# A change to a kernel

A Trainium2 kernel in Tile for eight cores. Each change is traced through the code before it is run; then its result is given, and at the end why.

## The inputs

From the reference program:

~~~python
kernel_name = 'mk_recurrent_d1_jaxref_r8_9c4b99'
~~~

The reference program's inputs, by name, type and shape, before any split over the cores:

~~~text
L0_attn_u: bfloat16 [2, 1024, 512]
L0_attn_Lambda_ri: bfloat16 [64, 2]
L0_attn_p_ri: bfloat16 [64, 2]
L0_attn_q_ri: bfloat16 [64, 2]
L0_attn_Vc_ri: bfloat16 [64, 64, 2]
L0_attn_Ct_ri: bfloat16 [1, 64, 2]
L0_attn_Bp: bfloat16 [64, 1]
L0_attn_D: bfloat16 [1]
L0_attn_log_step: bfloat16 [1]
L0_ffn_w1: bfloat16 [1376, 512]
L0_ffn_w3: bfloat16 [1376, 512]
L0_ffn_w2: bfloat16 [512, 1376]
L0_ffn_lora_A1: bfloat16 [16, 512]
L0_ffn_lora_B1: bfloat16 [1376, 16]
L0_ffn_lora_A3: bfloat16 [16, 512]
L0_ffn_lora_B3: bfloat16 [1376, 16]
L0_ffn_lora_A2: bfloat16 [16, 1376]
L0_ffn_lora_B2: bfloat16 [512, 16]
~~~

## The kernel

This version passes the check below.

~~~python
import contextlib
import math
import ml_dtypes
import numpy as np
import concourse.bass as bass
import concourse.tile as tile
from concourse import mybir
from concourse.libnrt import (
    PhysicalAddress,
    get_dma_mask_from_physical,
    logical_to_physical_core_id,
)
F32 = mybir.dt.float32
BF16 = mybir.dt.bfloat16
ALU = mybir.AluOpType
ACTF = mybir.ActivationFunctionType
AX = mybir.AxisListType
ENG = mybir.EngineType
DIM, HID, R, NST, L = 512, 1376, 16, 64, 512
U32 = mybir.dt.uint32
SEG = 172
NWARM = 9
GROUP = [list(range(8))]
def input_shard_spec():
    return {"L0_attn_u": ("core_a", ("core_b", "hbm"), None)}
NF = L // 8
W_CS, W_CR, W_TW = 2 * NF, 1, 16
def _tables():
    j = np.arange(NF)
    rows = []
    for rk in range(8):
        f = 16 * rk + j % 16
        l = 128 * (j // 16) + f
        c, sn = np.cos(np.pi * l / L), np.sin(np.pi * l / L)
        cr = c[:, None]
        c = np.where(l == L // 2, 0.0, c)
        cs = np.repeat(np.concatenate([c, sn])[None], NST, axis=0)
        u = np.arange(4)[None, ::-1]
        w = np.exp(1j * np.pi * l / L)[:, None] * np.exp(2j * np.pi * l[:, None] * u / L) / L
        wre = np.stack([w.real, -w.imag], axis=-1)
        wim = np.stack([w.imag, w.real], axis=-1)
        tw = np.concatenate([wre, wim], axis=1).reshape(NF, W_TW)
        ph = 2 * np.pi * f[:, None] * np.arange(128)[None, ::-1] / 128
        rows.append(np.concatenate([cs, cr, tw, np.cos(ph), -np.sin(ph)], axis=1))
    return np.ascontiguousarray(np.concatenate(rows, axis=0).astype(np.float32))
def kernel(tc: tile.TileContext, ins: dict, outs: list) -> None:
    nc = tc.nc
    V, S, G, PE = nc.vector, nc.scalar, nc.gpsimd, nc.tensor
    x_d = ins["L0_attn_u"][0]
    out_d = outs[0].rearrange("b t d -> (b t) d")
    w1, w3, w2 = ins["L0_ffn_w1"], ins["L0_ffn_w3"], ins["L0_ffn_w2"]
    eye = np.eye(128)
    tab_d = nc.inline_tensor(_tables(), name="tab_r")
    id_d = nc.inline_tensor(
        np.concatenate([eye, eye[::-1]], axis=1).astype(ml_dtypes.bfloat16), name="tab_id"
    )
    kpad = nc.dram_tensor("kpad", [1, 128 + L], BF16)
    with (
        tc.sbuf_pool(name="keep", bufs=1) as kp,
        tc.sbuf_pool(name="work", bufs=3) as wk,
        tc.psum_pool(name="ph", bufs=2) as ph,
        tc.psum_pool(name="po", bufs=1) as po,
        tc.psum_pool(name="pt", bufs=2) as pt,
    ):
        def dap(t, off, ap):
            v = t[tuple([slice(0, 1)] + [slice(None)] * (len(t.shape) - 1))]
            return bass.AP(tensor=v.tensor, offset=v.offset + off, ap=ap)
        x = kp.tile([128, 2, DIM], BF16, name="x")
        idj = kp.tile([128, 256], BF16, name="idj")
        ident = idj[:, 0:128]
        x1 = [kp.tile([128, 8, 256], BF16, name=f"x1_{t}") for t in range(2)]
        x1.append(kp.tile([128, 4, 256], BF16, name="x1_2"))
        x3 = [kp.tile([128, 8, 256], BF16, name=f"x3_{t}") for t in range(2)]
        x3.append(kp.tile([128, 4, 256], BF16, name="x3_2"))
        xr = kp.tile([128, 4, 256], BF16, name="xr")
        x2 = kp.tile([128, 17, 348], BF16, name="x2")
        aa = kp.tile([128, DIM], BF16, name="aa")
        bs = [kp.tile([32, 4, 2, 4, R], BF16, name=f"bs{i}") for i in range(2)]
        bl = [kp.tile([44, 8, R], BF16, name=f"bl{i}") for i in range(2)]
        bb = kp.tile([32, 5, 4, 2, 2, 32], BF16, name="bb")
        br = kp.tile([64, 8, 2, 2, 32], BF16, name="br")
        b2 = kp.tile([128, 4, R], BF16, name="b2")
        prm = kp.tile([NST, 4, 2], BF16, name="prm")
        vc = kp.tile([NST, NST, 2], BF16, name="vc")
        bp = kp.tile([NST, NST], BF16, name="bp")
        ls = kp.tile([NST, 1], BF16, name="ls")
        dsk = kp.tile([1, 1], BF16, name="dsk")
        tabs = kp.tile([NST, W_CS + W_CR + W_TW + 256], F32, name="tabs")
        kp32 = kp.tile([128, 4], F32, name="kp32")
        kall = kp.tile([128, 8, 4], F32, name="kall")
        def ldw(eng, xt, w, t):
            for n in range(2):
                for a2 in range(2):
                    p = 64 * n + 32 * a2
                    if t < 2:
                        src = dap(w, (2 * t + n) * DIM + 256 * a2,
                                  [[4 * DIM, 32], [SEG * DIM, 8], [1, 256]])
                    else:
                        src = dap(w, (SEG * n + 128) * DIM + 256 * a2,
                                  [[DIM, 32], [2 * SEG * DIM, 4], [1, 256]])
                    eng.dma_start(out=xt[p : p + 32], in_=src)
        def late(i):
            G.dma_start(
                out=bl[i][:], in_=dap(ins[LB[i]], 128 * R, [[R, 44], [SEG * R, 8], [1, R]])
            )
        LB = ("L0_ffn_lora_B1", "L0_ffn_lora_B3")
        mh = kp.tile([128, 1], F32, name="mh")
        zer = kp.tile([128, 1], F32, name="zer")
        wz = kp.tile([128, 512], BF16, name="wz")
        zro = kp.tile([1, 128], BF16, name="zro")
        xn = kp.tile([128, 2, DIM], BF16, name="xn")
        xnT = [kp.tile([128, 4, 256], BF16, name=f"xnT{i}") for i in range(2)]
        xnS = kp.tile([128, 4, 256], BF16, name="xnS")
        low = kp.tile([128, 256], BF16, name="low")
        lowt = kp.tile([128, 256], F32, name="lowt")
        mk2 = kp.tile([128, 2], F32, name="mk2")
        aT = kp.tile([128, 4, 128], BF16, name="aT")
        bT = kp.tile([128, 2, 6, 128], BF16, name="bT")
        gT = kp.tile([128, 6, 2, 256], BF16, name="gT")
        y1 = [kp.tile([128, 4, 4, 32, 2], BF16, name=f"y1_{t}") for t in range(5)]
        y3 = [kp.tile([128, 4, 4, 32, 2], BF16, name=f"y3_{t}") for t in range(5)]
        yr = kp.tile([128, 4, 4, 32, 2], BF16, name="yr")
        y2f = kp.tile([128, 2, 2, 17, 32, 2], BF16, name="y2f")
        y2b = kp.tile([128, 3, 17, 32], BF16, name="y2b")
        b2x = kp.tile([128, 4, 4, 32], BF16, name="b2x")
        b2T = kp.tile([128, DIM], BF16, name="b2T")
        s_sb = kp.tile([128, L], BF16, name="s_sb")
        s_s1 = kp.tile([128, L], BF16, name="s_s1")
        low2 = kp.tile([128, 256], BF16, name="low2")
        opp = po.tile([128, 2, 2, 256], F32, name="opp")
        ops = [opp[:, t].rearrange("p a b -> p (a b)") for t in range(2)]
        pieces = [(0, 0, 256), (0, 256, 512), (1, 0, 256), (1, 256, 512)]
        res = [kp.tile([128, 8, c1 - c0], BF16, name=f"res{i}") for i, (t, c0, c1) in enumerate(pieces)]
        hl = [slice(0, 64), slice(64, 128)]
        sends = [(0, hl[0]), (0, hl[1]), (1, slice(0, 128)), (2, slice(0, 128)), (3, hl[0]), (3, hl[1])]
        shared = [r[:] for r in res]
        stack = contextlib.ExitStack()
        cc = stack.enter_context(
            tc.collective(replica_groups=GROUP, shared_outs=shared + [kall[:]], sems=len(sends) + 1)
        )
        order = tc.manual_schedule()
        order.__enter__()
        nc.sync.dma_start(out=x[:, 0, :], in_=x_d[0:128, :])
        S.dma_start(out=x[:, 1, :], in_=x_d[128:256, :])
        nc.sync.dma_start(out=idj[:], in_=id_d[:, :])
        V.memset(zer[:], 0.0)
        V.memset(wz[:], 0.0)
        V.memset(mh[:], -0.5)
        V.memset(mk2[:], 0.0)
        for i in range(2):
            for n in range(2):
                V.memset(mk2[64 * n + 32 * i : 64 * n + 32 * i + 32, i : i + 1], 2.0)
        V.memset(aa[0:64], 0.0)
        V.memset(bb[:], 0.0)
        SY = nc.sync
        for i, nm in enumerate(("L0_ffn_lora_A1", "L0_ffn_lora_A3")):
            SY.dma_start(out=aa[32 * i : 32 * i + R, :], in_=ins[nm][:, :])
        for i in range(2):
            SY.dma_start(
                out=bs[i][:].rearrange("j a n t r -> j (a n) (t r)"),
                in_=dap(ins[LB[i]], 0, [[4 * R, 32], [SEG * R, 8], [1, 4 * R]]),
            )
        ldw(SY, x1[0], w1, 0)
        ldw(SY, x3[0], w3, 0)
        ldw(SY, x1[1], w1, 1)
        SY.dma_start(out=dsk[:], in_=dap(ins["L0_attn_D"], 0, [[1, 1], [1, 1]]))
        ldw(SY, x3[1], w3, 1)
        def ldp(i, nm):
            G.dma_start(out=prm[:, i, :], in_=dap(ins["L0_attn_" + nm], 0, [[2, NST], [1, 2]]))
        G.dma_start(out=bp[:], in_=dap(ins["L0_attn_Bp"], 0, [[0, NST], [1, NST]]))
        G.dma_start(out=vc[:], in_=ins["L0_attn_Vc_ri"][:, :, :])
        ldp(1, "p_ri")
        ldp(2, "Ct_ri")
        S.activation(out=zro[:], in_=wz[0:1, 0:128], func=ACTF.Silu)
        pid = S.partition_id()
        S.copy(out=aa[64:128], in_=aa[0:64])
        S.copy(out=bT[:, :, 5], in_=wz[:, 0:256].rearrange("p (i c) -> p i c", i=2))
        S.copy(out=x2[:, 0:16, 344:348], in_=wz[:, 0:64].rearrange("p (a d) -> p a d", d=4))
        def ld2(a):
            SY.dma_start(
                out=x2[32 * a : 32 * a + 32, 0:16, 0:344],
                in_=w2[:, 344 * a : 344 * (a + 1)].rearrange("(b j) o -> j b o", j=32),
            )
        ld2(0)
        ldw(SY, x1[2], w1, 2)
        ld2(1)
        ldw(SY, x3[2], w3, 2)
        ld2(2)
        ld2(3)
        def warm(k, n):
            for i in range(k):
                PE.matmul(ops[0][:, 0:n], lhsT=wz[:, 0:128], rhs=wz[:, 0:n], start=True, stop=True)
        warm(8, 512)
        def mk_aT():
            ap = ph.tile([128, 4, 128], BF16, name="hp")
            for k in range(4):
                for n in range(2):
                    PE.transpose(ap[64 * n : 64 * n + 64, k, :], aa[:, 4 * n + k : DIM : 8], ident)
            S.copy(out=aT[:], in_=ap[:])
        def mk_bT():
            tp = opp[:, 0, 0].bitcast(BF16).rearrange("p (g c) -> p g c", g=4)
            for g in range(4):
                for a in range(4):
                    PE.transpose(
                        tp[:, g, 32 * a : 32 * a + 32],
                        bb[:, g, a].rearrange("j n i r -> j (n i r)"), idj[0:32, 0:32],
                    )
            def evac():
                for i in range(2):
                    S.mul(out=bT[:, i, 0:4], in_=tp, mul=mk2[:, i : i + 1])
            return evac
        mk_aT()
        mvs, rss, ves = [], [], []
        for t in range(2):
            mvs.append(wk.tile([128, 2], F32, name="mv"))
            rss.append(wk.tile([128, 1], F32, name="rs"))
            ves.append(wk.tile([128, 1], F32, name="ve"))
        def stats(t):
            st = wk.tile([128, 6], F32, name="st")
            V.bn_stats(out=st[:], in_=x[:, t, :])
            return st
        def rstd(t, st):
            V.bn_aggr(out=mvs[t][:], in_=st[:])
            V.tensor_scalar_add(out=ves[t][:], in0=mvs[t][:, 1:2], scalar1=1e-5)
            G.tensor_tensor(out=rss[t][:], in0=ves[t][:], in1=mh[:], op=ALU.pow)
        def norm(t):
            V.tensor_scalar(
                out=xn[:, t, :], in0=x[:, t, :], scalar1=mvs[t][:, 0:1], scalar2=rss[t][:],
                op0=ALU.subtract, op1=ALU.mult,
            )
        def flip(y, xt):
            V.transpose(
                y[:].rearrange("p q a j e -> p q a (j e)").bitcast(U32),
                xt.bitcast(U32).rearrange("p a (i q) -> p q a i", q=4),
            )
        def fl(y, xs, u):
            flip(y[u], xs[u // 2][:, slice(u % 2, 8, 2) if u < 4 else slice(0, 4), :])
        rstd(0, stats(0))
        ldp(3, "q_ri")
        st1 = stats(1)
        norm(0)
        rstd(1, st1)
        for i in range(2):
            for n in range(2):
                V.tensor_copy(
                    out=bb[:, 0:4, :, n, i, 0:R],
                    in_=bs[i][:].rearrange("j a v (h n) r -> j n (v h) a r", n=2)[:, n],
                )
        norm(1)
        s4 = S4(nc, kp, pt, prm, vc, bp, ls, dsk, tabs, kpad, idj[:, 128:256])
        s4.vb()
        fl(y1, x1, 0)
        ldp(0, "Lambda_ri")
        G.dma_start(out=ls[:], in_=dap(ins["L0_attn_log_step"], 0, [[0, NST], [1, 1]]))
        T2 = [slice(0, 128), slice(128, 256)]
        FT = slice(0, 256)
        tps = []
        for t in range(2):
            for h in range(2):
                pool, nm = (ph, "hp") if t and h else (pt, "tp")
                tp = pool.tile([128, 4, 128], BF16, name=nm)
                tps.append(tp)
                for k in range(4):
                    for n in range(2):
                        PE.transpose(
                            tp[64 * n : 64 * n + 64, k, :], xn[:, t, 4 * h + k : DIM : 8], ident
                        )
            if t == 0:
                for h in range(2):
                    S.copy(out=xnT[h][:, :, T2[t]], in_=tps[2 * t + h][:])
                S.dma_start(out=tabs[:], in_=tab_d[bass.ds(pid * NF, NF), :])
                bTe = mk_bT()
            else:
                S.copy(out=xnT[0][:, :, T2[1]], in_=tps[2][:])
                V.tensor_copy(out=xnT[1][:, :, T2[1]], in_=tps[3][:])
        bTe()
        fl(y3, x3, 0)
        s4.params()
        def mk_bT2():
            tp = pt.tile([128, 128], BF16, name="tp")
            for a in range(4):
                PE.transpose(
                    tp[:, 32 * a : 32 * a + 32],
                    bb[:, 4, a].rearrange("j n i r -> j (n i r)"), idj[0:32, 0:32],
                )
            for i in range(2):
                S.mul(out=bT[:, i, 4], in_=tp[:], mul=mk2[:, i : i + 1])
        def mk_bT3():
            tr = pt.tile([128, 128], BF16, name="tp")
            for m in range(8):
                PE.transpose(
                    tr[:, 16 * m : 16 * m + 12],
                    br[32:44, m].rearrange("j n i r -> j (n i r)"), idj[32:44, 32:44],
                )
            for i in range(2):
                S.mul(
                    out=bT[:, i, 5].rearrange("p (m j) -> p m j", j=16)[:, :, 0:12],
                    in_=tr[:].rearrange("p (m j) -> p m j", j=16)[:, :, 0:12],
                    mul=mk2[:, i : i + 1],
                )
        def mk_low():
            lps = [pt.tile([128, 256], F32, name="tp") for n in range(2)]
            for k in range(4):
                for n in range(2):
                    q = slice(64 * n, 64 * n + 64)
                    PE.matmul(
                        lps[n][:], lhsT=aT[q, k, :], rhs=xnT[n][q, k, :], start=k == 0, stop=k == 3,
                        tile_position=(64 * n, 0),
                    )
            S.copy(out=lowt[:], in_=lps[0][:])
            return lambda: V.tensor_tensor(out=low[:], in0=lps[1][:], in1=lowt[:], op=ALU.add)
        def main(hp, y, i, ts=FT, st=None):
            st = i == 0 if st is None else st
            for k in range(8):
                for n in range(2):
                    q = slice(64 * n, 64 * n + 64)
                    PE.matmul(
                        hp[:, n, i, ts], lhsT=y[q, k // 2, :, :, k % 2].rearrange("p a j -> p (a j)"),
                        rhs=xnT[k // 4][q, k % 4, ts], start=k == 0 and st, stop=False, tile_position=(64 * n, 0),
                        skip_group_check=True,
                    )
        def lora(hp, g, n, i, m, ts):
            p = slice(64 * n, 64 * n + 64)
            PE.matmul(
                hp[:, n, m, ts], lhsT=bT[p, i, 2 * (g % 2) + g // 2 if g < 4 else g, :], rhs=low[p, ts], start=False, stop=True,
                tile_position=(64 * n, 0), skip_group_check=True,
            )
        def acts(hp, u, ts, e):
            sg = wk.tile([128, 2, 256], BF16, name="sg")
            h3 = wk.tile([128, 2, 256], BF16, name="h3")
            if u < 5:
                S.activation(out=sg[:, :, ts], in_=hp[:, :, 0, ts], func=ACTF.Silu)
                S.copy(out=h3[:, :, ts], in_=hp[:, :, 1, ts])
                return lambda: e.tensor_tensor(
                    out=gT[:, u, :, ts], in0=h3[:, :, ts], in1=sg[:, :, ts], op=ALU.mult
                )
            S.activation(out=sg[:, 0, ts], in_=hp[:, 0, 0, ts], func=ACTF.Silu)
            S.copy(out=h3[:, 0, ts], in_=hp[:, 1, 0, ts])
            return lambda: e.tensor_tensor(
                out=gT[:, 5, 0, ts], in0=h3[:, 0, ts], in1=sg[:, 0, ts], op=ALU.mult
            )
        hps = {}
        def loras_mm(u, ts=FT):
            hp = hps[u]
            if u < 5:
                for i in range(2):
                    for n in range(2):
                        lora(hp, u, n, i, i, ts)
            else:
                for n in range(2):
                    lora(hp, u, n, n, 0, ts)
        def loras(u, ts=FT, e=V):
            loras_mm(u, ts)
            return acts(hps[u], u, ts, e)
        def new(u):
            hps[u] = opp if u == 2 else ph.tile([128, 2, 2, 256], F32, name="hp")
        def xns(t):
            tp = pt.tile([128, 4, 128], BF16, name="tp")
            for k in range(4):
                PE.transpose(tp[:, k, :], xn[:, t, 128 * k : 128 * k + 128], ident)
            S.copy(out=xnS[:, :, t * 128 : (t + 1) * 128], in_=tp[:])
        new(0)
        main(hps[0], y1[0], 0, T2[0])
        main(hps[0], y1[0], 0, T2[1], False)
        mlow = mk_low()
        brf = br[:].rearrange("p a b c d -> p (a b c d)")
        for h in range(2):
            S.copy(out=brf[:, 512 * h : 512 * h + 512], in_=wz[0:64, :])
        S.copy(out=x2[:, 16, 0:348], in_=wz[:, 0:348])
        main(hps[0], y3[0], 1)
        fl(y1, x1, 1)
        mlow()
        fl(y3, x3, 1)
        new(1)
        main(hps[1], y1[1], 0)
        loras_mm(0)
        fl(y1, x1, 2)
        s4.skip()
        s4.grid()
        fl(y3, x3, 2)
        m0 = acts(hps[0], 0, FT, G)
        S.copy(out=xr[:].rearrange("p a d -> p (a d)")[:, 0:512], in_=wz[:])
        S.copy(out=xr[:].rearrange("p a d -> p (a d)")[:, 512:1024], in_=wz[:])
        for i, w in enumerate((w1, w3)):
            for a2 in range(2):
                for n in range(2):
                    p = 64 * i + 32 * a2 + 16 * n
                    SY.dma_start(
                        out=xr[p : p + 12],
                        in_=dap(w, (SEG * n + 160) * DIM + 256 * a2,
                                [[DIM, 12], [2 * SEG * DIM, 4], [1, 256]]),
                    )
        main(hps[1], y3[1], 1)
        def w2c(g, n):
            if g < 4:
                return y2f[:, g % 2, g // 2, :, :, n]
            return y2b[:, n if g == 4 else 2]
        chunks = [(g, n) for g in range(5) for n in range(2)] + [(5, 0)]
        fin = [kp.tile([128, c1 - c0], BF16, name=f"fin{i}") for i, (t, c0, c1) in enumerate(pieces)]
        def conv(t):
            spt = pt.tile([128, L], F32, name="tp")
            for m in range(4):
                PE.matmul(
                    spt[:, 128 * m :], lhsT=xnS[:, m, T2[t]],
                    rhs=s4.hrev[:, L - 1 : 128 * m - 1 if m else None : -1],
                    start=m == 0, stop=m == 3, skip_group_check=True,
                )
            return spt
        def down_low(l2):
            for i in range(11):
                g, n = chunks[i]
                q = 32 * (i % 4)
                PE.matmul(
                    l2[q : q + 32, :], lhsT=w2c(g, n)[:, 16, :], rhs=gT[:, g, n],
                    start=i < 4, stop=i > 6, tile_position=(0, q),
                    skip_group_check=True,
                )
        def bank(pc):
            return (hps[6] if pc % 2 else opp)[:, pc // 2, 0]
        def dmain(pc, i0, i1):
            t, c0, c1 = pieces[pc]
            for i in range(i0, i1):
                g, n = chunks[i]
                PE.matmul(
                    bank(pc), lhsT=gT[:, g, n, T2[t]],
                    rhs=w2c(g, n)[:, c0 // 32 : c1 // 32, :], start=i == 0, stop=False,
                )
        def dlow(pc):
            t, c0, c1 = pieces[pc]
            PE.matmul(bank(pc), lhsT=low2[:, T2[t]], rhs=b2T[:, c0:c1], start=False, stop=True)
        def down(pc, sv):
            t, c0, c1 = pieces[pc]
            op = bank(pc)
            sg2 = wk.tile([128, DIM], BF16, name="sg2")
            n = c1 - c0
            S.activation(out=sg2[:, 0:n], in_=op, func=ACTF.Silu)
            pr = wk.tile([128, DIM], BF16, name="pr")
            def tail():
                V.tensor_tensor(
                    out=pr[:, 0:n], in0=sg2[:, 0:n], in1=sv[:, c0:c1], op=ALU.mult
                )
                V.tensor_tensor(out=fin[pc][:], in0=pr[:, 0:n], in1=x[:, t, c0:c1], op=ALU.add)
            return tail
        xf = x2[:].bitcast(U32)
        def flip2(v, k):
            V.transpose(
                y2f[:, v, k].rearrange("p b j e -> p b (j e)").bitcast(U32),
                xf[:, :, 86 * v + k : 86 * v + k + 64 : 2],
            )
        fl(y1, x1, 3)
        m1 = loras(1, e=G)
        s4.kernel_a()
        for i in range(2):
            late(i)
        for a in range(4):
            G.dma_start(
                out=x2[32 * a : 32 * a + R, 16, 0:344],
                in_=ins["L0_ffn_lora_A2"][:, 344 * a : 344 * (a + 1)],
            )
        new(2)
        main(hps[2], y1[2], 0)
        s4.chain()
        fl(y3, x3, 3)
        G.dma_start(out=b2[:], in_=ins["L0_ffn_lora_B2"].rearrange("(p k) r -> p k r", k=4))
        main(hps[2], y3[2], 1)
        m2 = loras(2, e=G)
        fl(y1, x1, 4)
        new(3)
        main(hps[3], y1[3], 0)
        for i in range(2):
            G.tensor_copy(
                out=bb[:, 4, :, :, i, 0:R], in_=bl[i][0:32].rearrange("j (a n) r -> j a n r", n=2)
            )
            G.tensor_copy(out=br[32:44, :, i, i, 0:R], in_=bl[i][32:44])
        G.dma_start(out=kpad[0:1, L : L + 128], in_=zro[:])
        mk_bT2()
        s4.kernel_b(kp32)
        m0()
        cc.remote_dma_broadcast_einops(kall[:], kp32[:], remote_sem=cc.sems[6], repeat="R p f -> S p R f")
        fl(y3, x3, 4)
        m1()
        m2()
        main(hps[3], y3[3], 1)
        m3 = loras(3, e=G)
        mk_bT3()
        xns(0)
        m3()
        G.memset(b2x[:], 0.0)
        G.tensor_scalar(
            out=b2x[:, :, :, 0:R], in0=b2[:].unsqueeze(2).broadcast_to([128, 4, 4, R]),
            scalar1=2.0, scalar2=None, op0=ALU.mult,
        )
        flip2(0, 0)
        flip2(1, 0)
        cc.wait_inc(cc.sems[6], 16, acquire=[kall[:]])
        s4.kernel_c(kall)
        new(4)
        main(hps[4], y1[4], 0)
        xns(1)
        main(hps[4], y3[4], 1)
        m4 = loras(4, e=G)
        m4()
        flip(yr, xr[:])
        new(5)
        main(hps[5], yr, 0)
        m5 = loras(5, e=G)
        dmain(0, 0, 4)
        new(6)
        dmain(1, 0, 4)
        flip2(0, 1)
        flip2(1, 1)
        for n in range(2):
            V.transpose(y2b[:, n], x2[:, :, SEG * n + 128 : SEG * n + 160])
        rem = x2[:, :, 160:176]
        aps = [list(d) for d in rem.ap]
        V.transpose(
            y2b[:, 2].rearrange("p b (n s) -> p b n s", n=2),
            bass.AP(tensor=rem.tensor, offset=rem.offset, ap=aps[:2] + [[SEG, 2]] + aps[2:]),
        )
        m5()
        tp = pt.tile([128, 4, 128], BF16, name="tp")
        for k in range(4):
            PE.transpose(tp[:, k, :], b2x[:, k].rearrange("p c r -> p (c r)"), ident)
        S.copy(out=b2T[:].rearrange("p (f k) -> p k f", k=4), in_=tp[:])
        dmain(0, 4, 11)
        l2 = pt.tile([128, 256], F32, name="tp")
        down_low(l2)
        V.tensor_copy(out=low2[:], in_=l2[:])
        sp0 = conv(0)
        dlow(0)
        tail0 = down(0, sp0)
        dmain(1, 4, 11)
        dlow(1)
        tail0()
        S.copy(out=s_sb[:, 256:512], in_=sp0[:, 256:512])
        down(1, s_sb)()
        sp1 = conv(1)
        S.copy(out=s_s1[:], in_=sp1[:])
        for pc in (2, 3):
            dmain(pc, 0, 11)
            dlow(pc)
            down(pc, s_s1)()
        order.__exit__(None, None, None)
        with stack:
            for arm in tc.SwitchCoreId([ENG.Pool, ENG.SP]):
                rank = arm.logical % 8
                base = arm.logical - rank
                phys = [
                    logical_to_physical_core_id(base + r, arm.node_id_4, trn_type="TRN2")
                    for r in range(8)
                ]
                masks = [get_dma_mask_from_physical(phys[r], phys[0]) for r in range(8)]
                if rank == 0:
                    cc.wait_entry_barrier(synchronizes=shared)
                    ov = out_d.rearrange("(r t p) d -> t p r d", t=2, p=128)
                    n = sum(bin(masks[r]).count("1") for r in range(1, 8))
                    def own(i):
                        t, c0, c1 = pieces[i]
                        nc.sync.dma_start(out=ov[t][:, 0, c0:c1], in_=fin[i][:])
                    own(0)
                    own(1)
                    for k, (i, q) in enumerate(sends):
                        t, c0, c1 = pieces[i]
                        if k in (3, 4):
                            own(i)
                        cc.wait_inc(cc.sems[k], n, acquire=[res[i][q, :, :]])
                        nc.sync.dma_start(out=ov[t][q, 1:8, c0:c1], in_=res[i][q, 1:8, :])
                else:
                    pa = PhysicalAddress.from_phys(phys[0], node_id=arm.node_id_4)
                    for k, (i, q) in enumerate(sends):
                        cc.remote_dma(
                            res[i][q, rank, :], fin[i][q, :], remote_sem=cc.sems[k],
                            pid=pa.pnc, routing_id=pa.rid, dma_engine_mask=masks[rank],
                        )
class S4:
    def __init__(self, nc, kp, pt, prm, vc, bp, ls, dsk, tabs, kpad, anti):
        o = W_CS
        self.__dict__.update(
            nc=nc, kp=kp, pt=pt, prm=prm, vc=vc, bp=bp, ls=ls, dsk=dsk, kpad=kpad, anti=anti,
            cs=tabs[:, 0:o], cr=tabs[:, o : o + W_CR], tw=tabs[:, o + W_CR : o + W_CR + W_TW],
            dft=tabs[:, o + W_CR + W_TW :],
        )
    def vb(self):
        nc, kp = self.nc, self.kp
        T = self.T = kp.tile([NST, 2, 2], F32, name="s4T")
        vb = kp.tile([NST, 2, NST], F32, name="vb")
        nc.vector.tensor_tensor(
            out=vb[:], in0=self.vc[:].rearrange("p m c -> p c m"),
            in1=self.bp[:].unsqueeze(1).broadcast_to([NST, 2, NST]), op=ALU.mult,
        )
        nc.vector.reduce_sum(out=T[:, 0, :], in_=vb[:], axis=AX.X)
    def params(self):
        nc, kp = self.nc, self.kp
        V, G, S = nc.vector, nc.gpsimd, nc.scalar
        one = kp.tile([NST, 1], F32, name="c_e")
        G.memset(one[:], math.e)
        par = self.par = kp.tile([NST, 27], F32, name="par")
        nls = kp.tile([NST, 1], F32, name="nls")
        sig = par[:, 26:27]
        pf = kp.tile([NST, 4, 2], F32, name="pf")
        T = self.T
        Q = kp.tile([NST, 2, 2], F32, name="s4Q")
        G.tensor_copy(out=pf[:, 1:4], in_=self.prm[:, 1:4])
        G.tensor_copy(out=T[:, 1, :], in_=pf[:, 1, :])
        G.tensor_copy(out=Q[:, :, 0], in_=T[:, :, 1])
        G.tensor_scalar(out=Q[:, :, 1], in0=T[:, :, 0], scalar1=-1.0, scalar2=None, op0=ALU.mult)
        pv = par[:, 0:12].rearrange("p (j i c) -> p j i c", j=2, i=3)
        vf = pv[:, :, 0:2, :]
        ma = kp.tile([NST, 2, 2, 2], F32, name="ma")
        mb = kp.tile([NST, 2, 2, 2], F32, name="mb")
        for m, src, c in ((ma, T, 0), (mb, Q, 1)):
            G.tensor_tensor(
                out=m[:], in0=src[:].unsqueeze(1).broadcast_to([NST, 2, 2, 2]),
                in1=pf[:, 2:4, c : c + 1].unsqueeze(3).broadcast_to([NST, 2, 2, 2]), op=ALU.mult,
            )
        G.tensor_tensor(out=vf, in0=ma[:], in1=mb[:], op=ALU.add)
        def neg(o, i):
            G.tensor_scalar(out=o, in0=i, scalar1=-1.0, scalar2=None, op0=ALU.mult)
        neg(pv[:, 0, 2, 0:1], pv[:, 0, 1, 1:2])
        G.tensor_copy(out=pv[:, 0, 2, 1:2], in_=pv[:, 0, 1, 0:1])
        G.tensor_copy(out=pv[:, 1, 2, 0:1], in_=pv[:, 1, 0, 1:2])
        neg(pv[:, 1, 2, 1:2], pv[:, 1, 0, 0:1])
        vff = par[:, 0:12].rearrange("p (a c) -> p a c", c=2)
        vef = par[:, 12:24].rearrange("p (a c) -> p a c", c=2)
        G.tensor_copy(out=vef[:, :, 0], in_=vff[:, :, 1])
        neg(vef[:, :, 1], vff[:, :, 0])
        G.tensor_scalar(out=nls[:], in0=self.ls[:], scalar1=-1.0, scalar2=None, op0=ALU.mult)
        G.tensor_tensor(out=sig, in0=one[:], in1=nls[:], op=ALU.pow)
        G.tensor_scalar(out=sig, in0=sig, scalar1=2.0, scalar2=None, op0=ALU.mult)
        G.tensor_scalar(out=par[:, 24:25], in0=self.prm[:, 0, 0:1], scalar1=-1.0, scalar2=None, op0=ALU.mult)
        G.tensor_copy(out=par[:, 25:26], in_=self.prm[:, 0, 1:2])
    def skip(self):
        G = self.nc.gpsimd
        self.dz = self.kp.tile([1, 4], BF16, name="dz")
        G.memset(self.dz[:], 0.0)
        G.tensor_scalar(out=self.dz[:, 3:4], in0=self.dsk[:], scalar1=0.125, scalar2=None, op0=ALU.mult)
    def grid(self):
        nc, kp, par = self.nc, self.kp, self.par
        V = nc.vector
        C, Sn = self.cs[:, 0:NF], self.cs[:, NF : 2 * NF]
        fe = kp.tile([NST, 2, NF], F32, name="fe")
        sq = kp.tile([NST, 2, NF], F32, name="sq")
        t1 = kp.tile([NST, NF], F32, name="t1")
        d2 = kp.tile([NST, NF], F32, name="d2")
        ge = self.ge = kp.tile([NST, 2, NF], F32, name="ge")
        S = nc.scalar
        S.mul(out=t1[:], in_=C, mul=par[:, 25:26])
        S.mul(out=fe[:, 0], in_=C, mul=par[:, 24:25])
        V.scalar_tensor_tensor(
            out=fe[:, 1], in0=Sn, scalar=par[:, 26:27], in1=t1[:], op0=ALU.mult, op1=ALU.subtract
        )
        V.tensor_tensor(out=sq[:], in0=fe[:], in1=fe[:], op=ALU.mult)
        V.tensor_tensor(out=d2[:], in0=sq[:, 0], in1=sq[:, 1], op=ALU.add)
        V.reciprocal(out=d2[:], in_=d2[:])
        V.tensor_tensor(
            out=ge[:], in0=fe[:], in1=d2[:].unsqueeze(1).broadcast_to([NST, 2, NF]), op=ALU.mult
        )
    def kernel_a(self):
        kkp = self.pt.tile([NF, 12], F32, name="tp")
        for j in range(2):
            self.nc.tensor.matmul(
                kkp[:], lhsT=self.ge[:, j, :], rhs=self.par[:, 12 * j : 12 * j + 12],
                start=j == 0, stop=j == 1,
            )
        self.kkp = kkp
    def chain(self):
        nc, kp, cr = self.nc, self.kp, self.cr
        V = nc.vector
        kk = kp.tile([NF, 1, 6, 2], F32, name="kk")
        V.tensor_copy(out=kk[:].rearrange("p a b c -> p (a b c)"), in_=self.kkp[:])
        def tl(n, shape=(NF, 1, 2)):
            return kp.tile(list(shape), F32, name=n)
        def bc(ap):
            return ap.unsqueeze(2).broadcast_to([NF, 1, 2])
        den, dsq, rm = tl("den"), tl("dsq"), tl("rm", (NF, 1))
        V.tensor_tensor(out=den[:], in0=kk[:, :, 4, :], in1=bc(cr), op=ALU.mult)
        m = tl("mm", (NF, 1, 2, 2, 2))
        for i, k in enumerate((3, 5)):
            V.tensor_tensor(
                out=m[:, :, i], in0=kk[:, :, 1:3, :],
                in1=kk[:, :, k, :].unsqueeze(3).broadcast_to([NF, 1, 2, 2]), op=ALU.mult,
            )
        V.tensor_scalar_add(out=den[:, :, 0], in0=den[:, :, 0], scalar1=1.0)
        p4 = tl("p4", (NF, 1, 2, 2))
        V.tensor_tensor(out=p4[:], in0=m[:, :, :, 0, :], in1=m[:, :, :, 1, :], op=ALU.add)
        V.tensor_tensor(out=dsq[:], in0=den[:], in1=den[:], op=ALU.mult)
        nm = tl("nm", (NF, 1, 2, 2))
        V.tensor_tensor(
            out=nm[:], in0=p4[:], in1=den[:].unsqueeze(3).broadcast_to([NF, 1, 2, 2]), op=ALU.mult
        )
        V.tensor_tensor(out=rm[:], in0=dsq[:, :, 0], in1=dsq[:, :, 1], op=ALU.add)
        A = tl("at")
        V.tensor_tensor(out=A[:], in0=nm[:, :, 0], in1=nm[:, :, 1], op=ALU.add)
        V.reciprocal(out=rm[:], in_=rm[:])
        V.tensor_tensor(out=rm[:], in0=rm[:], in1=cr, op=ALU.mult)
        V.tensor_tensor(out=A[:], in0=A[:], in1=bc(rm[:]), op=ALU.mult)
        V.tensor_tensor(out=A[:], in0=kk[:, :, 0, :], in1=A[:], op=ALU.subtract)
        zp = tl("zp", (NF, 8, 2))
        V.tensor_tensor(
            out=zp[:], in0=self.tw.rearrange("p (a b) -> p a b", a=8),
            in1=A[:, 0, :].unsqueeze(1).broadcast_to([NF, 8, 2]), op=ALU.mult,
        )
        self.z = kp.tile([NF, 8], F32, name="z")
        V.reduce_sum(out=self.z[:], in_=zp[:], axis=AX.X)
    def kernel_b(self, kp32):
        nc, z = self.nc, self.z
        PE = nc.tensor
        kps = self.pt.tile([128, 4], F32, name="tp")
        PE.matmul(kps[:], lhsT=self.dft[:, 0:128], rhs=z[:, 0:4], start=True, stop=False)
        PE.matmul(kps[:], lhsT=self.dft[:, 128:256], rhs=z[:, 4:8], start=False, stop=False)
        PE.matmul(kps[:], lhsT=self.anti[0:1, :], rhs=self.dz[:], start=False, stop=True)
        nc.vector.tensor_copy(out=kp32[:], in_=kps[:])
    def kernel_c(self, kall):
        nc, kp = self.nc, self.kp
        ks = kp.tile([128, 4], F32, name="ks")
        kbf = kp.tile([128, 4], BF16, name="kbf")
        nc.vector.reduce_sum(out=ks[:], in_=kall[:].rearrange("p r u -> p u r"), axis=AX.X)
        nc.vector.tensor_copy(out=kbf[:], in_=ks[:])
        kpad = self.kpad
        nc.sync.dma_start(out=kpad[0, 0:L].rearrange("(p u) -> p u", u=4), in_=kbf[:])
        base = kpad[0:1, :]
        rd = bass.AP(tensor=base.tensor, offset=base.offset, ap=[[1, 128], [1, L]])
        self.hrev = kp.tile([128, L], BF16, name="hrev")
        nc.sync.dma_start(out=self.hrev[:], in_=rd)
~~~

## The check

Each version is built for the chip and then run in the instruction-level simulator with its race detector on. The run must end, and the outputs must be finite and agree with the reference within bounds. A version can fail by a data race, a semaphore race, a deadlock, NaN or inf, wrong values, a read of memory that it has not written, or a refusal by the build. The simulator fills memory that was never written with NaN and refuses most reads of bytes that still belong to an earlier tile. Tile gives a tile its slot at its first write; tiles of one tag take their slots in the order in which the code first writes them, while other ready work may be reordered; a deadlock over slots is found when the kernel is built. The race detector takes semaphore waits and drains, with what follows from them, as order. Queue order serves between TensorE's matmuls and transposes, except in the row-tile case below; on another engine it does not order a compute instruction's write after an earlier compute instruction's read, whatever the distance. It also counts as data races, when nothing orders them, two engines on one PSUM bank and 32-partition quadrant, reads included; two matmuls from different row tiles of one tiling mode into one bank and quadrant; and two Pool instructions in which different Q7 cores both read or both write the same 16 partitions, the cores being counted from each operand's start partition. A wait on an engine's compute instruction covers its earlier compute instructions. Most reads of SBUF or PSUM bytes last written under another tensor's name are refused, padding included.

## Change 1, to the kernel above

~~~diff
--- before.py
+++ after.py
@@ -24,7 +24,7 @@
 def input_shard_spec():
     return {"L0_attn_u": ("core_a", ("core_b", "hbm"), None)}
 NF = L // 8
-W_CS, W_CR, W_TW = 2 * NF, 1, 16
+W_CS, W_CR, W_TW = 2 * NF, 1, 8
 def _tables():
     j = np.arange(NF)
     rows = []
@@ -32,16 +32,17 @@
         f = 16 * rk + j % 16
         l = 128 * (j // 16) + f
         c, sn = np.cos(np.pi * l / L), np.sin(np.pi * l / L)
-        cr = c[:, None]
+        cr = np.tile(c[:, None], (2, 1))
         c = np.where(l == L // 2, 0.0, c)
-        cs = np.repeat(np.concatenate([c, sn])[None], NST, axis=0)
+        cs = np.repeat(np.concatenate([c, sn])[None], 128, axis=0)
         u = np.arange(4)[None, ::-1]
         w = np.exp(1j * np.pi * l / L)[:, None] * np.exp(2j * np.pi * l[:, None] * u / L) / L
         wre = np.stack([w.real, -w.imag], axis=-1)
         wim = np.stack([w.imag, w.real], axis=-1)
-        tw = np.concatenate([wre, wim], axis=1).reshape(NF, W_TW)
+        tw = np.concatenate([wre, wim], axis=0).reshape(128, W_TW)
         ph = 2 * np.pi * f[:, None] * np.arange(128)[None, ::-1] / 128
-        rows.append(np.concatenate([cs, cr, tw, np.cos(ph), -np.sin(ph)], axis=1))
+        dft = np.concatenate([np.cos(ph), -np.sin(ph)], axis=0)
+        rows.append(np.concatenate([cs, cr, tw, dft], axis=1))
     return np.ascontiguousarray(np.concatenate(rows, axis=0).astype(np.float32))
 def kernel(tc: tile.TileContext, ins: dict, outs: list) -> None:
     nc = tc.nc
@@ -51,9 +52,7 @@
     w1, w3, w2 = ins["L0_ffn_w1"], ins["L0_ffn_w3"], ins["L0_ffn_w2"]
     eye = np.eye(128)
     tab_d = nc.inline_tensor(_tables(), name="tab_r")
-    id_d = nc.inline_tensor(
-        np.concatenate([eye, eye[::-1]], axis=1).astype(ml_dtypes.bfloat16), name="tab_id"
-    )
+    id_d = nc.inline_tensor(eye.astype(ml_dtypes.bfloat16), name="tab_id")
     kpad = nc.dram_tensor("kpad", [1, 128 + L], BF16)
     with (
         tc.sbuf_pool(name="keep", bufs=1) as kp,
@@ -66,8 +65,8 @@
             v = t[tuple([slice(0, 1)] + [slice(None)] * (len(t.shape) - 1))]
             return bass.AP(tensor=v.tensor, offset=v.offset + off, ap=ap)
         x = kp.tile([128, 2, DIM], BF16, name="x")
-        idj = kp.tile([128, 256], BF16, name="idj")
-        ident = idj[:, 0:128]
+        idj = kp.tile([128, 128], BF16, name="idj")
+        ident = idj[:]
         x1 = [kp.tile([128, 8, 256], BF16, name=f"x1_{t}") for t in range(2)]
         x1.append(kp.tile([128, 4, 256], BF16, name="x1_2"))
         x3 = [kp.tile([128, 8, 256], BF16, name=f"x3_{t}") for t in range(2)]
@@ -84,8 +83,8 @@
         vc = kp.tile([NST, NST, 2], BF16, name="vc")
         bp = kp.tile([NST, NST], BF16, name="bp")
         ls = kp.tile([NST, 1], BF16, name="ls")
-        dsk = kp.tile([1, 1], BF16, name="dsk")
-        tabs = kp.tile([NST, W_CS + W_CR + W_TW + 256], F32, name="tabs")
+        dsk = kp.tile([128, 4], BF16, name="dsk")
+        tabs = kp.tile([128, W_CS + W_CR + W_TW + 128], F32, name="tabs")
         kp32 = kp.tile([128, 4], F32, name="kp32")
         kall = kp.tile([128, 8, 4], F32, name="kall")
         def ldw(eng, xt, w, t):
@@ -150,6 +149,7 @@
         for i in range(2):
             for n in range(2):
                 V.memset(mk2[64 * n + 32 * i : 64 * n + 32 * i + 32, i : i + 1], 2.0)
+        V.memset(dsk[:], 0.0)
         V.memset(aa[0:64], 0.0)
         V.memset(bb[:], 0.0)
         SY = nc.sync
@@ -163,7 +163,7 @@
         ldw(SY, x1[0], w1, 0)
         ldw(SY, x3[0], w3, 0)
         ldw(SY, x1[1], w1, 1)
-        SY.dma_start(out=dsk[:], in_=dap(ins["L0_attn_D"], 0, [[1, 1], [1, 1]]))
+        SY.dma_start(out=dsk[127:128, 3:4], in_=dap(ins["L0_attn_D"], 0, [[1, 1], [1, 1]]))
         ldw(SY, x3[1], w3, 1)
         def ldp(i, nm):
             G.dma_start(out=prm[:, i, :], in_=dap(ins["L0_attn_" + nm], 0, [[2, NST], [1, 2]]))
@@ -247,7 +247,7 @@
                     in_=bs[i][:].rearrange("j a v (h n) r -> j n (v h) a r", n=2)[:, n],
                 )
         norm(1)
-        s4 = S4(nc, kp, pt, prm, vc, bp, ls, dsk, tabs, kpad, idj[:, 128:256])
+        s4 = S4(nc, kp, pt, prm, vc, bp, ls, dsk, tabs, kpad)
         s4.vb()
         fl(y1, x1, 0)
         ldp(0, "Lambda_ri")
@@ -268,7 +268,7 @@
             if t == 0:
                 for h in range(2):
                     S.copy(out=xnT[h][:, :, T2[t]], in_=tps[2 * t + h][:])
-                S.dma_start(out=tabs[:], in_=tab_d[bass.ds(pid * NF, NF), :])
+                S.dma_start(out=tabs[:], in_=tab_d[bass.ds(pid * 128, 128), :])
                 bTe = mk_bT()
             else:
                 S.copy(out=xnT[0][:, :, T2[1]], in_=tps[2][:])
@@ -277,25 +277,23 @@
         fl(y3, x3, 0)
         s4.params()
         def mk_bT2():
-            tp = pt.tile([128, 128], BF16, name="tp")
+            tt = pt.tile([128, 2, 128], BF16, name="tp")
+            tp, tr = tt[:, 0], tt[:, 1]
             for a in range(4):
                 PE.transpose(
                     tp[:, 32 * a : 32 * a + 32],
                     bb[:, 4, a].rearrange("j n i r -> j (n i r)"), idj[0:32, 0:32],
                 )
-            for i in range(2):
-                S.mul(out=bT[:, i, 4], in_=tp[:], mul=mk2[:, i : i + 1])
-        def mk_bT3():
-            tr = pt.tile([128, 128], BF16, name="tp")
             for m in range(8):
                 PE.transpose(
                     tr[:, 16 * m : 16 * m + 12],
                     br[32:44, m].rearrange("j n i r -> j (n i r)"), idj[32:44, 32:44],
                 )
             for i in range(2):
+                S.mul(out=bT[:, i, 4], in_=tp, mul=mk2[:, i : i + 1])
                 S.mul(
                     out=bT[:, i, 5].rearrange("p (m j) -> p m j", j=16)[:, :, 0:12],
-                    in_=tr[:].rearrange("p (m j) -> p m j", j=16)[:, :, 0:12],
+                    in_=tr.rearrange("p (m j) -> p m j", j=16)[:, :, 0:12],
                     mul=mk2[:, i : i + 1],
                 )
         def mk_low():
@@ -375,7 +373,6 @@
         main(hps[1], y1[1], 0)
         loras_mm(0)
         fl(y1, x1, 2)
-        s4.skip()
         s4.grid()
         fl(y3, x3, 2)
         m0 = acts(hps[0], 0, FT, G)
@@ -449,7 +446,6 @@
             )
         fl(y1, x1, 3)
         m1 = loras(1, e=G)
-        s4.kernel_a()
         for i in range(2):
             late(i)
         for a in range(4):
@@ -459,6 +455,7 @@
             )
         new(2)
         main(hps[2], y1[2], 0)
+        s4.kernel_a()
         s4.chain()
         fl(y3, x3, 3)
         G.dma_start(out=b2[:], in_=ins["L0_ffn_lora_B2"].rearrange("(p k) r -> p k r", k=4))
@@ -482,8 +479,8 @@
         m2()
         main(hps[3], y3[3], 1)
         m3 = loras(3, e=G)
-        mk_bT3()
         xns(0)
+        xns(1)
         m3()
         G.memset(b2x[:], 0.0)
         G.tensor_scalar(
@@ -491,45 +488,43 @@
             scalar1=2.0, scalar2=None, op0=ALU.mult,
         )
         flip2(0, 0)
-        flip2(1, 0)
         cc.wait_inc(cc.sems[6], 16, acquire=[kall[:]])
         s4.kernel_c(kall)
+        flip2(1, 0)
         new(4)
         main(hps[4], y1[4], 0)
-        xns(1)
         main(hps[4], y3[4], 1)
         m4 = loras(4, e=G)
         m4()
         flip(yr, xr[:])
         new(5)
         main(hps[5], yr, 0)
-        m5 = loras(5, e=G)
-        dmain(0, 0, 4)
+        m5 = loras(5, e=V)
         new(6)
-        dmain(1, 0, 4)
         flip2(0, 1)
         flip2(1, 1)
+        dmain(0, 0, 8)
         for n in range(2):
             V.transpose(y2b[:, n], x2[:, :, SEG * n + 128 : SEG * n + 160])
+        m5()
         rem = x2[:, :, 160:176]
         aps = [list(d) for d in rem.ap]
         V.transpose(
             y2b[:, 2].rearrange("p b (n s) -> p b n s", n=2),
             bass.AP(tensor=rem.tensor, offset=rem.offset, ap=aps[:2] + [[SEG, 2]] + aps[2:]),
         )
-        m5()
         tp = pt.tile([128, 4, 128], BF16, name="tp")
         for k in range(4):
             PE.transpose(tp[:, k, :], b2x[:, k].rearrange("p c r -> p (c r)"), ident)
         S.copy(out=b2T[:].rearrange("p (f k) -> p k f", k=4), in_=tp[:])
-        dmain(0, 4, 11)
+        dmain(0, 8, 11)
         l2 = pt.tile([128, 256], F32, name="tp")
         down_low(l2)
         V.tensor_copy(out=low2[:], in_=l2[:])
         sp0 = conv(0)
         dlow(0)
         tail0 = down(0, sp0)
-        dmain(1, 4, 11)
+        dmain(1, 0, 11)
         dlow(1)
         tail0()
         S.copy(out=s_sb[:, 256:512], in_=sp0[:, 256:512])
@@ -573,11 +568,11 @@
                             pid=pa.pnc, routing_id=pa.rid, dma_engine_mask=masks[rank],
                         )
 class S4:
-    def __init__(self, nc, kp, pt, prm, vc, bp, ls, dsk, tabs, kpad, anti):
+    def __init__(self, nc, kp, pt, prm, vc, bp, ls, dsk, tabs, kpad):
         o = W_CS
         self.__dict__.update(
-            nc=nc, kp=kp, pt=pt, prm=prm, vc=vc, bp=bp, ls=ls, dsk=dsk, kpad=kpad, anti=anti,
-            cs=tabs[:, 0:o], cr=tabs[:, o : o + W_CR], tw=tabs[:, o + W_CR : o + W_CR + W_TW],
+            nc=nc, kp=kp, pt=pt, prm=prm, vc=vc, bp=bp, ls=ls, dsk=dsk, kpad=kpad,
+            cs=tabs[0:NST, 0:o], cr=tabs[:, o : o + W_CR], tw=tabs[:, o + W_CR : o + W_CR + W_TW],
             dft=tabs[:, o + W_CR + W_TW :],
         )
     def vb(self):
@@ -629,11 +624,6 @@
         G.tensor_scalar(out=sig, in0=sig, scalar1=2.0, scalar2=None, op0=ALU.mult)
         G.tensor_scalar(out=par[:, 24:25], in0=self.prm[:, 0, 0:1], scalar1=-1.0, scalar2=None, op0=ALU.mult)
         G.tensor_copy(out=par[:, 25:26], in_=self.prm[:, 0, 1:2])
-    def skip(self):
-        G = self.nc.gpsimd
-        self.dz = self.kp.tile([1, 4], BF16, name="dz")
-        G.memset(self.dz[:], 0.0)
-        G.tensor_scalar(out=self.dz[:, 3:4], in0=self.dsk[:], scalar1=0.125, scalar2=None, op0=ALU.mult)
     def grid(self):
         nc, kp, par = self.nc, self.kp, self.par
         V = nc.vector
@@ -642,7 +632,7 @@
         sq = kp.tile([NST, 2, NF], F32, name="sq")
         t1 = kp.tile([NST, NF], F32, name="t1")
         d2 = kp.tile([NST, NF], F32, name="d2")
-        ge = self.ge = kp.tile([NST, 2, NF], F32, name="ge")
+        ge = self.ge = kp.tile([NST, 2, 2, NF], F32, name="ge")
         S = nc.scalar
         S.mul(out=t1[:], in_=C, mul=par[:, 25:26])
         S.mul(out=fe[:, 0], in_=C, mul=par[:, 24:25])
@@ -653,40 +643,41 @@
         V.tensor_tensor(out=d2[:], in0=sq[:, 0], in1=sq[:, 1], op=ALU.add)
         V.reciprocal(out=d2[:], in_=d2[:])
         V.tensor_tensor(
-            out=ge[:], in0=fe[:], in1=d2[:].unsqueeze(1).broadcast_to([NST, 2, NF]), op=ALU.mult
+            out=ge[:], in0=fe[:].unsqueeze(2).broadcast_to([NST, 2, 2, NF]),
+            in1=d2[:].unsqueeze(1).unsqueeze(1).broadcast_to([NST, 2, 2, NF]), op=ALU.mult,
         )
     def kernel_a(self):
-        kkp = self.pt.tile([NF, 12], F32, name="tp")
+        kkp = self.pt.tile([128, 12], F32, name="tp")
         for j in range(2):
             self.nc.tensor.matmul(
-                kkp[:], lhsT=self.ge[:, j, :], rhs=self.par[:, 12 * j : 12 * j + 12],
+                kkp[:], lhsT=self.ge[:, j].rearrange("p a b -> p (a b)"), rhs=self.par[:, 12 * j : 12 * j + 12],
                 start=j == 0, stop=j == 1,
             )
         self.kkp = kkp
     def chain(self):
         nc, kp, cr = self.nc, self.kp, self.cr
         V = nc.vector
-        kk = kp.tile([NF, 1, 6, 2], F32, name="kk")
+        kk = kp.tile([128, 1, 6, 2], F32, name="kk")
         V.tensor_copy(out=kk[:].rearrange("p a b c -> p (a b c)"), in_=self.kkp[:])
-        def tl(n, shape=(NF, 1, 2)):
+        def tl(n, shape=(128, 1, 2)):
             return kp.tile(list(shape), F32, name=n)
         def bc(ap):
-            return ap.unsqueeze(2).broadcast_to([NF, 1, 2])
-        den, dsq, rm = tl("den"), tl("dsq"), tl("rm", (NF, 1))
+            return ap.unsqueeze(2).broadcast_to([128, 1, 2])
+        den, dsq, rm = tl("den"), tl("dsq"), tl("rm", (128, 1))
         V.tensor_tensor(out=den[:], in0=kk[:, :, 4, :], in1=bc(cr), op=ALU.mult)
-        m = tl("mm", (NF, 1, 2, 2, 2))
+        m = tl("mm", (128, 1, 2, 2, 2))
         for i, k in enumerate((3, 5)):
             V.tensor_tensor(
                 out=m[:, :, i], in0=kk[:, :, 1:3, :],
-                in1=kk[:, :, k, :].unsqueeze(3).broadcast_to([NF, 1, 2, 2]), op=ALU.mult,
+                in1=kk[:, :, k, :].unsqueeze(3).broadcast_to([128, 1, 2, 2]), op=ALU.mult,
             )
         V.tensor_scalar_add(out=den[:, :, 0], in0=den[:, :, 0], scalar1=1.0)
-        p4 = tl("p4", (NF, 1, 2, 2))
+        p4 = tl("p4", (128, 1, 2, 2))
         V.tensor_tensor(out=p4[:], in0=m[:, :, :, 0, :], in1=m[:, :, :, 1, :], op=ALU.add)
         V.tensor_tensor(out=dsq[:], in0=den[:], in1=den[:], op=ALU.mult)
-        nm = tl("nm", (NF, 1, 2, 2))
+        nm = tl("nm", (128, 1, 2, 2))
         V.tensor_tensor(
-            out=nm[:], in0=p4[:], in1=den[:].unsqueeze(3).broadcast_to([NF, 1, 2, 2]), op=ALU.mult
+            out=nm[:], in0=p4[:], in1=den[:].unsqueeze(3).broadcast_to([128, 1, 2, 2]), op=ALU.mult
         )
         V.tensor_tensor(out=rm[:], in0=dsq[:, :, 0], in1=dsq[:, :, 1], op=ALU.add)
         A = tl("at")
@@ -695,27 +686,24 @@
         V.tensor_tensor(out=rm[:], in0=rm[:], in1=cr, op=ALU.mult)
         V.tensor_tensor(out=A[:], in0=A[:], in1=bc(rm[:]), op=ALU.mult)
         V.tensor_tensor(out=A[:], in0=kk[:, :, 0, :], in1=A[:], op=ALU.subtract)
-        zp = tl("zp", (NF, 8, 2))
+        zp = tl("zp", (128, 4, 2))
         V.tensor_tensor(
-            out=zp[:], in0=self.tw.rearrange("p (a b) -> p a b", a=8),
-            in1=A[:, 0, :].unsqueeze(1).broadcast_to([NF, 8, 2]), op=ALU.mult,
-        )
-        self.z = kp.tile([NF, 8], F32, name="z")
+            out=zp[:], in0=self.tw.rearrange("p (a b) -> p a b", a=4),
+            in1=A[:, 0, :].unsqueeze(1).broadcast_to([128, 4, 2]), op=ALU.mult,
+        )
+        self.z = kp.tile([128, 4], F32, name="z")
         V.reduce_sum(out=self.z[:], in_=zp[:], axis=AX.X)
     def kernel_b(self, kp32):
-        nc, z = self.nc, self.z
-        PE = nc.tensor
+        nc = self.nc
         kps = self.pt.tile([128, 4], F32, name="tp")
-        PE.matmul(kps[:], lhsT=self.dft[:, 0:128], rhs=z[:, 0:4], start=True, stop=False)
-        PE.matmul(kps[:], lhsT=self.dft[:, 128:256], rhs=z[:, 4:8], start=False, stop=False)
-        PE.matmul(kps[:], lhsT=self.anti[0:1, :], rhs=self.dz[:], start=False, stop=True)
+        nc.tensor.matmul(kps[:], lhsT=self.dft, rhs=self.z[:], start=True, stop=True)
         nc.vector.tensor_copy(out=kp32[:], in_=kps[:])
     def kernel_c(self, kall):
         nc, kp = self.nc, self.kp
         ks = kp.tile([128, 4], F32, name="ks")
         kbf = kp.tile([128, 4], BF16, name="kbf")
         nc.vector.reduce_sum(out=ks[:], in_=kall[:].rearrange("p r u -> p u r"), axis=AX.X)
-        nc.vector.tensor_copy(out=kbf[:], in_=ks[:])
+        nc.vector.tensor_tensor(out=kbf[:], in0=ks[:], in1=self.dsk[:], op=ALU.add)
         kpad = self.kpad
         nc.sync.dma_start(out=kpad[0, 0:L].rearrange("(p u) -> p u", u=4), in_=kbf[:])
         base = kpad[0:1, :]
~~~

### Trace

**Step 1. The hunks in order.**
- `W_TW` goes from 16 to 8. `cr`, `tw` and the DFT table are stacked to 128 rows per rank, and `cs` is repeated 128 times.
- `id_d` and `idj` lose the reversed eye, becoming [128,128].
- `dsk` becomes [128,4], with a memset and a one-element DMA into `[127:128, 3:4]`. `tabs` becomes [128, 128+1+8+128].
- The `S4` constructor loses `anti`. The `tabs` load uses `pid * 128`.
- `mk_bT2` absorbs `mk_bT3`, so two `pt` tiles become one `tt` [128,2,128] BF16.
- `s4.skip()` is gone. `kernel_a` moves to just before `chain`.
- `xns(1)` moves up beside `xns(0)`. `flip2(1, 0)` moves behind `kernel_c`.
- `m5` goes to VectorE and moves up. `dmain(0,0,4)`/`(1,0,4)` become `dmain(0,0,8)`, `(0,8,11)` and `(1,0,11)`.
- `ge` becomes [NST, 2, 2, NF]; `kkp`, `kk`, the chain temporaries, `zp` and `z` get 128 rows. `kernel_b` has one matmul, and `kernel_c` adds `dsk`.

**Step 2. Tables.** With NF = 64, `wre` and `wim` are each (64,4,2). Joined on axis 0 they make (128,4,2), reshaped to (128,8). `cs` is 128×128, `cr` 128×1 and `dft` 128×128, so a row is 265 columns, equal to the `tabs` width of 128+1+8+128. Eight ranks make 1024 rows. Rank 0 reads 0..127, rank 3 reads 384..511 and rank 7 reads 896..1023. Both ends stay inside the tensor.

**Step 3. The spectral arithmetic.** Does doubling the partitions keep the sum? `ge[:, j]` is [NST,2,64] with both copies equal, so `lhsT` has 128 columns and `kkp` row p+64 repeats row p. `cr` is tiled the same way. Hence `A` is equal in both halves. Rows 0..63 of `z` use `wre` and rows 64..127 use `wim`. The matmul contracts 128 rows against `cos` above and `-sin` below, which is the old two-matmul sum. Operands start at partition 0 on both sides, and the output is 16 bytes per partition in one bank. The arithmetic agrees.

**Step 4. The skip term.** Formerly `dz[3] = 0.125*D` went through row 0 of the reversed eye, which has its one at column 127. Each of eight ranks added D/8 at (127,3), and `reduce_sum` gave D. Now `in1=self.dsk[:]` adds D at (127,3) once, after the reduction. Who writes the other 511 elements of `dsk`? `V.memset(dsk[:], 0.0)` comes before the SP DMA of the one element. That overlap is a tracked write after write, and the add is a tracked read. `ks` is F32 and `dsk` BF16, both in SBUF at partition 0, which VectorE takes. No `anti` user remains.

**Step 5. Tile slots in `pt` (tag "tp", two slots).** From `mk_low` the order is two `lps`, then `kkp`, `tt`, `kps`, `xns(0)`, `xns(1)`, the b2 transpose, `l2`, `sp0`, `sp1`. `lps` readers are the ScalarE copy and `mlow`, both issued before. `kkp` is evacuated at once by `chain`. `tt` is read by four `S.mul` in `mk_bT2`, `kps` by its copy, and each `xns` by its own copy. Before `sp1` the reader of `l2` is the `low2` copy, already issued. No request precedes the release it needs, so this shows no cycle.

**Step 6. The merged `mk_bT2`.** `tt` is 2*128*2 = 512 bytes per partition, padded to one 2 KiB bank; `tp` is bytes 0..255 and `tr` bytes 256..511 of the same bank. The writers are:
- `bb[:, 4, a].rearrange(...), idj[0:32, 0:32]`: contraction rows are SBUF partitions 0..31, the output is 128 partitions.
- `br[32:44, m].rearrange(...), idj[32:44, 32:44]`: contraction rows are partitions 32..43, the output is 128 partitions.

Is the input there? `G.tensor_copy(out=br[32:44, ...])` and the `bb[:, 4]` copies precede the call, and `brf` was filled earlier from `wz`. Data is not the problem.

Do the two groups share a row tile? By the Trainium skill's TensorE page, the row of the tile position follows from where the operands start in SBUF. The first four instructions sit on row tile 0 and the next eight on row tile 32. Each needs one 32-row strip and 128 columns, so the tiling mode looks the same. Trip a=3 writes `tp[:, 96:128]`, and trip m=0 writes `tr[:, 0:12]` directly behind it. Nothing between them waits: the `S.mul` calls come after both loops.

**Step 7. Is an order available?** The two groups write disjoint columns but the same bank and all four quadrants. The PSUM page says that different row tiles may not access one bank at the same time, that software must synchronise them, and that a collision is by bank and quadrant even at disjoint columns. The check likewise excepts row tiles from TensorE queue order. Two instructions of one engine get no semaphore between them from the framework, whose own notes ask for a separate PSUM tile per row tile. The earlier code had that: `tp` and `tr` were separate `pt` tiles, hence separate banks. Other row-tiled pairs keep apart: `main` and `lora` use `hp[:, n, ...]`, one 2 KiB bank per n, and `mk_low` uses `lps[n]`. The merge breaks the separation. The suspicion stands as a data race on PSUM.

**Step 8. The remaining moves.** `dmain(0,0,8)` uses chunks g = 0..3, hence `y2f` k 0 and 1; all four `flip2` calls precede it. Its bank is `opp[:,0,0]`, last read by the `acts` of unit 2, tracked. `dmain(0,8,11)` reads `y2b` and `gT[:,5,0]` after their writers. `hps[6]` first gets written in `dmain(1,0,11)`, after `hps[4]` was read. `m5` on VectorE reads SBUF `h3` and `sg`, legal. `flip2(1,0)` behind `kernel_c` still precedes its readers. The widened temporaries add only a few hundred bytes per partition.

**Step 9. Forecast.** Arithmetic, table indices, slots and first writes hold. The one fault is `tt`: transposes from row tiles 0 and 32 write one bank and all its quadrants back to back, with no wait. It lies on every schedule, since the code order is fixed. The remaining doubt is whether the detector assigns the 32-row and 12-row transposes to one tiling mode; both round to 32 rows. A data race report is expected.

Verdict before the run: it fails with a data race (chance of passing: 8 in 100).

### Result

The version failed with a data race.

~~~text
concourse.bass_interp.WorkerRaceCondition: Worker process crashed during simulation: 1 (exit code 1), 2 (exit code 1), 3 (exit code 1), 4 (exit code 1), 5 (exit code 1), 6 (exit code 1), 7 (exit code 1), 8 (exit code 1)
Worker 1 raised bass_rust.PsumBankConflict: PSUM bank conflict (core 0): PE WRITE(tp_612) and the earlier PE WRITE(tp_612) both use PSUM bank 6, partitions 0-31, and nothing orders them: the earlier instruction is PE instruction #434 and engine PE is only synchronized with PE instructions through #280. PSUM collision: two Tensor Engine matmuls from different row tiles (stationary operands at SBUF partitions 0 and 32, tiling mode 32x128) write the same PSUM bank quadrant (partitions 0-127 and 0-127) without ordering. The PE array runs different row tiles of one tiling mode concurrently; on trn2 [cut]
Prior Instruction I-616 :  PE Matmult out=[dt.bfloat16@tp_612_set+96:[[256, 128], [1, 32]]] in=[dt.bfloat16@idj_110_set:[[128, 32], [1, 32]], dt.bfloat16@bb_124_set+2432:[[2560, 32], [1, 128]]] start_tensor_calc=True stop_tensor_calc=True is_transpose=True tile_size=(32, 128) tile_position=(0, 0) ldweights=False  layer=timed_kernel
Current Instruction I-617 :  PE Matmult out=[dt.bfloat16@tp_612_set+128:[[256, 128], [1, 12]]] in=[dt.bfloat16@idj_110_set+4128:[[128, 12], [1, 12]], dt.bfloat16@br_125_set+32768:[[1024, 12], [1, 128]]] start_tensor_calc=True stop_tensor_calc=True is_transpose=True tile_size=(32, 128) tile_position=(32, 0) ldweights=False  layer=timed_kernel
Prior Instruction Traceback:
File "kernel.py", line 473, in kernel
mk_bT2()
File "kernel.py", line 283, in mk_bT2
PE.transpose(
~~~

## Trying a fix

Steps 6 and 7 found it: I-616 is trip a=3 writing tp_612+96 from row tile 0, and I-617 is trip m=0 writing +128 from row tile 32, both in bank 6. The `tp` and `tr` groups need separate PSUM tiles; no other printed bank mixes row tiles.

~~~diff
--- before.py
+++ after.py
@@ -278,6 +278,6 @@
         s4.params()
         def mk_bT2():
-            tt = pt.tile([128, 2, 128], BF16, name="tp")
-            tp, tr = tt[:, 0], tt[:, 1]
+            tt = [pt.tile([128, 128], BF16, name="tp") for i in range(2)]
+            tp, tr = tt[0][:], tt[1][:]
             for a in range(4):
                 PE.transpose(
~~~

Both tiles are live together, so the row tiles write different banks. The two `pt` slots suffice: the first write of `tp` follows the `lps` readers, that of `tr` follows the copy of `kkp` in `chain`, and `kps` and `xns(0)` follow the four `S.mul` calls. PSUM stays at eight banks. The extra tile only shifts slot parity. A later fault hidden by the first remains possible, but the moves checked in steps 4, 5 and 8 hold. Chance of passing: 90 in 100.

The patched version passed the check.

The run confirms that separate banks suffice, though the patched version was not run on a chip. The patch cures the fault. It gives up the one-bank merge and an overlap: `kps` now waits for the two `S.mul` reads of `tp`. "no other printed bank mixes row tiles" is too wide. One `pt` slot holds `lps[1]`, written from SBUF partition 64, and later tiles written from partition 0; the slot's release orders them.

## Why change 1 failed

The deciding rule, from the Trainium skill's PSUM page and the message alike, is that TensorE writes from different row tiles of one tiling mode may not meet unordered in one bank and quadrant, even at disjoint columns. Before the change `mk_bT3` had a tile of its own: either its bank differed, or its first write waited for the slot's release.

A chip is likely harmed (not run): the PSUM page measured error 1004 or silently wrong sums for two such TensorE writes. Those were matmuls with fp32 columns, so the bf16 transpose is an inference from them.

The trace in hindsight. The forecast was right, and by the reported cause; steps 6 and 7 decided it.

Step 8 is right in "`hps[6]` first gets written in `dmain(1,0,11)`, after `hps[4]` was read": with two `ph` slots and `opp` for unit 2, the order is 0, 1, 3, 4, 5, 6, so 6 does follow 4. Step 7's "hence separate banks" does not follow for the first kernel: `kps` comes between `tp` and `tr` there, so with two slots `tr` can take the bank that `tp` had, and then its wait for the release of `tp`, after the `S.mul` reads, is the order.

Step 9's doubt on tiling mode is settled, since both groups ran in one mode. Step 5's lack of a slot cycle is borne out for the failing version, which was built and simulated; the patched version, with one more `pt` tile, passed as well, which also bears out the moves of step 8 in the simulator. Step 7's remark on semaphores is too wide: it holds for two TensorE instructions on one tile, not for any engine's.

To carry over. When two groups of transposes or matmuls are merged into one PSUM tile, compare the SBUF start partitions of their operands: different row tiles of one tiling mode in one bank and quadrant need an order or separate banks, even at disjoint columns.
